# A change to a kernel

A Trainium2 kernel in raw Bass for eight cores. Each change is traced through the code before it is run; then its result is given, and at the end why.

## The inputs

From the reference program:

~~~python
kernel_name = 'mk_prb_d1_jaxref_1024_6d8bc7'
~~~

The reference program's inputs, by name, type and shape, before any split over the cores:

~~~text
L0_attn_x: float32 [8, 4096, 1024]
L0_attn_Wq: float32 [1024, 1024]
L0_attn_Wk: float32 [1024, 1024]
L0_attn_Wv: float32 [1024, 1024]
L0_attn_Wf: float32 [1024, 256]
L0_attn_g_norm_w: float32 [256]
L0_attn_Wo: float32 [1024, 1024]
L0_ffn_W_r: float32 [1024, 1024]
L0_ffn_W_k: float32 [1024, 1024]
L0_ffn_W_v: float32 [1024, 1024]
L0_ffn_mu_r: float32 [1024]
L0_ffn_mu_k: float32 [1024]
~~~

## The kernel

This version passes the check below. Parts that the changes do not touch are left out, as marked.

~~~python
import contextlib
import numpy as np
import ml_dtypes
import concourse.bass as bass
import concourse.mybir as mybir
from concourse.bass_utils import run_bass_kernel_spmd
F32 = mybir.dt.float32
BF16 = mybir.dt.bfloat16
AF = mybir.ActivationFunctionType
ALU = mybir.AluOpType
AX = mybir.AxisListType.X
EPS = 1e-5
SCALE = 0.0625
SEMS = (
    "d_const", "d_x0", "d_x1", "d_F0", "d_F1", "d_out0", "d_out1",
    "d_row", "d_lbc", "d_letc", "d_kT", "d_xT0", "d_xT1", "d_oT0", "d_oT1",
    "d_wq", "d_wk", "d_wrt", "d_wf", "d_wv", "d_wkt", "d_wvt0", "d_wvt1", "d_wo",
    "v_seq",
    "v_init",
    "v_ln",
    "v_mixr", "v_mixk",
# ... lines 22 to 35 left out
    "v_max",
    "v_wvt",
    "v_vf",
    "v_wo",
    "s_seq", "s_rstd", "s_q", "s_k", "s_r", "s_v", "s_kf", "s_ocp", "s_ssq", "s_rms",
    "s_e", "s_l", "s_lam", "s_gate", "s_sme", "s_xT",
    "g_xn", "g_kact",
    "t_q", "t_k", "t_r", "t_v", "t_kf", "t_vf", "t_wo", "t_f", "t_d",
    "t_A", "t_ST", "t_lg", "t_hk", "t_hv", "t_PtT", "t_B", "t_o", "t_xT",
)
EVAC = {"q": "s_q", "k": "s_k", "r": "s_r", "v": "s_v", "kf": "s_kf", "vf": "v_vf", "wo": "v_wo"}
# ... lines 47 to 54 stand in the diff
        order += [("kf", 4 * s + 1)]
        order += [("wo", p + 2), ("wo", p + 3)] if s else []
        order += [("kf", 4 * s + 2), ("kf", 4 * s + 3), ("v", 4 * s + 3)]
        order += [("vf", 4 * s + g) for g in range(4)]
    return order + [("wo", 4 * (ns - 1) + g) for g in range(4)]
class Waits:
    def __init__(self, engine):
        self.engine, self.seen = engine, {}
    def wait_ge(self, sem, value):
        if value > self.seen.get(sem, 0):
            self.seen[sem] = value
            self.engine.wait_ge(sem, value)
def build_program(T=4096):
    nc = bass.Bass("TRN2", target_bir_lowering=False, dynamic_dma_scratch_size=4096)
    NCH = T // 128
    NS = T // 256
    x_d = nc.dram_tensor("x", [T, 1024], F32, kind="ExternalInput").ap()
    w_d = {nm: nc.dram_tensor(nm, [1024, 1024], F32, kind="ExternalInput").ap()
           for nm in ("wq", "wk", "wv", "wo", "wrt", "wkt", "wvt")}
    w_d["wf"] = nc.dram_tensor("wf", [1024, 256], F32, kind="ExternalInput").ap()
    mur_d = nc.dram_tensor("mur", [128, 8], F32, kind="ExternalInput").ap()
    muk_d = nc.dram_tensor("muk", [128, 8], F32, kind="ExternalInput").ap()
    gnw_d = nc.dram_tensor("gnw", [256], F32, kind="ExternalInput").ap()
    identb_d = nc.dram_tensor("identb", [128, 128], BF16, kind="ExternalInput").ap()
    mask4_d = nc.dram_tensor("mask4", [128, 512], BF16, kind="ExternalInput").ap()
    utri_d = nc.dram_tensor("utri", [128, 128], BF16, kind="ExternalInput").ap()
    out_d = nc.dram_tensor("out", [T, 1024], F32, kind="ExternalOutput").ap()
    row_d = nc.dram_tensor("lamrow", [2, 512], F32).ap()
    es = contextlib.ExitStack()
    with es:
        def sb(name, shape, dt):
            return es.enter_context(nc.sbuf_tensor(name, shape, dt))
        def ps(name, shape, dt=F32):
            return es.enter_context(nc.psum_tensor(name, shape, dt))
        w_sb = {nm: sb(nm + "_sb", [128, 8192], BF16)
                for nm in ("wq", "wk", "wv", "wo", "wrt", "wkt", "wvt")}
        w_sb["wf"] = sb("wf_sb", [128, 2048], BF16)
        identb = sb("identb_sb", [128, 128], BF16)
        mask4 = sb("mask4_sb", [128, 512], BF16)
        utri = sb("utri_sb", [128, 128], BF16)
        mur = sb("mur_sb", [128, 8], F32)
        muk = sb("muk_sb", [128, 8], F32)
        gn = sb("gn_sb", [128, 256], F32)
        c_eps = sb("c_eps", [128, 1], F32)
        c_one = sb("c_one", [128, 1], F32)
        xnT = [sb("xnT0", [128, 8 * 272], BF16), sb("xnT1", [128, 8 * 272], BF16)]
# ... lines 101 to 108 stand in the diff
        xb = [sb("xb0", [128, 1024], F32), sb("xb1", [128, 1024], F32)]
        F_sb = [sb("F0", [128, 1024], F32), sb("F1", [128, 1024], F32)]
        t_r = sb("t_r", [128, 2048], F32)
        krelu = [sb("krelu0", [128, 512], BF16), sb("krelu1", [128, 512], BF16)]
        t_e = sb("t_e", [128, 512], F32)
        t_l = sb("t_l", [128, 512], F32)
        l_hi = sb("l_hi", [128, 512], BF16)
        l_lo = sb("l_lo", [128, 512], BF16)
        lam = sb("lam", [128, 512], F32)
        linv = sb("linv", [128, 512], F32)
        lbc = sb("lbc", [128, 512], F32)
# ... lines 120 to 122 left out
        kT = sb("kT", [128, 2048], BF16)
# ... lines 124 to 133 left out
        o_bf = [sb("o_bf0", [128, 1024], BF16), sb("o_bf1", [128, 1024], BF16)]
# ... lines 135 to 142 left out
        v3 = sb("v3", [128, 8], F32)
        rstd = sb("rstd", [128, 8], F32)
        osc = sb("osc", [128, 8], F32)
        ssm = sb("ssm", [128, 8], F32)
        negmax = sb("negmax", [128, 2], F32)
        pD = [ps("pD0", [128, 512]), ps("pD1", [128, 512]), ps("pD2", [128, 512])]
        pA = ps("pA", [128, 512])
        pL = ps("pL", [128, 512])
        pO = [ps("pO0", [128, 512]), ps("pO1", [128, 512])]
        pT = ps("pT", [128, 1024], BF16)
        S = {n: es.enter_context(nc.semaphore(n)) for n in SEMS}
# ... lines 154 to 159 stand in the diff
        def _(e):
            w = Waits(e)
            def load_x(s):
                for j in (0, 1):
                    w.wait_ge(S["g_xn"], 2 * (s - 1) + j + 1)
                    c = 2 * s + j
                    e.dma_start(out=xb[j][:], in_=x_d[c * 128:(c + 1) * 128, :]).then_inc(S["d_x%d" % j], 16)
            def last_gates(s):
                w.wait_ge(S["s_lam"], s + 1)
                e.dma_start(out=row_d[s % 2:s % 2 + 1, :], in_=lam[127:128, :]).then_inc(S["d_row"], 16)
                w.wait_ge(S["d_row"], 16 * (s + 1))
# ... lines 171 to 174 left out
                e.dma_start(out=letc[:, (s % 2) * 4:(s % 2) * 4 + 4],
                            in_=row_d[s % 2, :].rearrange("(a p) -> p a", p=128),
                            allow_slow_non_contiguous=True).then_inc(S["d_letc"], 16)
# ... lines 178 to 181 left out
            def tokens_by_feature(c):
                s, j = c // 2, c % 2
                w.wait_ge(S["g_xn"], c + 1)
                w.wait_ge(S["t_v"], 4 * (s - 1))
                w.wait_ge(S["v_mixk"], 9 * (s - 1))
                e.dma_start_transpose(out=xnT3[s % 2][:, :, 16 + j * 128:144 + j * 128],
                                      in_=xn_bf[:, j * 1024:(j + 1) * 1024]).then_inc(S["d_xT%d" % j], 16)
            def out_by_feature(c):
                j = c % 2
                w.wait_ge(S["v_osc"], 4 * c + 4)
                w.wait_ge(S["t_wo"], 2 * (c - 1))
                e.dma_start_transpose(out=oT[j][:].rearrange("p (i t) -> p i t", i=8), in_=o_bf[j][:]
                                      ).then_inc(S["d_oT%d" % j], 16)
            load_x(0)
# ... lines 196 to 214 stand in the diff
                    load_x(s + 2)
                last_gates(s)
                if s > 0:
                    store(2 * s - 2)
                    store(2 * s - 1)
            out_by_feature(2 * NS - 2)
            out_by_feature(2 * NS - 1)
            store(2 * NS - 2)
            store(2 * NS - 1)
            w.wait_ge(S["d_out0"], 16 * NS)
            w.wait_ge(S["d_out1"], 16 * NS)
        @blk.gpsimd
        def _(e):
            w = Waits(e)
            def load_w(nm):
                e.dma_start(out=w_sb[nm][:].rearrange("p (i c) -> p i c", i=8),
                            in_=w_d[nm].rearrange("(i p) c -> p i c", p=128)).then_inc(S["d_" + nm], 16)
# ... lines 232 to 240 stand in the diff
                                    op0=ALU.add, op1=ALU.mult).then_inc(S["g_xn"], 1)
            def square(s, g):
                n = 4 * s + g
                w.wait_ge(S["s_kf"], n + 1)
                w.wait_ge(S["t_vf"], 4 * s)
                e.tensor_tensor(out=kact[:, g * 512:(g + 1) * 512], in0=krelu[n % 2][:],
                                in1=krelu[n % 2][:], op=ALU.mult).then_inc(S["g_kact"], 1)
            def add_x(c):
                j = c % 2
                w.wait_ge(S["v_vf"], 2 * c + 2)
                e.dma_start(out=F_sb[j][:], in_=x_d[c * 128:(c + 1) * 128, :], accum_op=ALU.add
# ... lines 252 to 258 stand in the diff
                e.dma_start(out=w_sb["wvt"][:].rearrange("p (i c) -> p i c", i=8)[:, :, half],
# ... lines 260 to 272 stand in the diff
        def _(e):
            w = Waits(e)
            def free_bank(kind, i):
                n = PLACE[kind, i]
                if n >= 3:
                    before, i3 = ORDER[n - 3]
                    w.wait_ge(S[EVAC[before]], i3 + 1)
            def by_feature(kind, s, g, wt, src):
                free_bank(kind, 4 * s + g)
                bank = bank_of(kind, 4 * s + g)
                for t2 in (0, 1):
# ... lines 284 to 287 left out
                m.then_inc(S["t_" + kind], 1)
            def by_token(kind, i, h2, wt, src, ready=None):
                free_bank(kind, i)
                bank = bank_of(kind, i)
                for d in range(8):
                    if ready is not None:
                        w.wait_ge(ready[0], ready[1] + d // 2 + 1)
                    m = e.matmul(out=bank[:], lhsT=src(d),
                                 rhs=wt[:, d * 1024 + h2 * 512:d * 1024 + h2 * 512 + 512],
                                 start=(d == 0), stop=(d == 7))
# ... lines 298 to 306 stand in the diff
                by_feature("k", s, g, w_sb["wk"], lambda d: xnT3[s % 2][:, d, 16:272])
            def r(s, g):
                w.wait_ge(S["d_wrt"], 16)
                w.wait_ge(S["v_mixr"], 8 * s + 8)
                j = g // 2
                by_token("r", 4 * s + g, g % 2, w_sb["wrt"],
                         lambda d: xr[:, d * 256 + j * 128:d * 256 + j * 128 + 128])
            def v(s, g):
                w.wait_ge(S["d_wv"], 16)
                j = g // 2
                by_token("v", 4 * s + g, g % 2, w_sb["wv"],
                         lambda d: xnT3[s % 2][:, d, 16 + j * 128:144 + j * 128])
            def kf(s, g):
                w.wait_ge(S["d_wkt"], 16)
                w.wait_ge(S["v_mixk"], 9 * s + 8)
                by_feature("kf", s, g, w_sb["wkt"], lambda d: xk[:, d * 256:(d + 1) * 256])
            def vf(s, g):
                w.wait_ge(S["v_wvt"], 2 * (g % 2) + 2)
                j = g // 2
                by_token("vf", 4 * s + g, g % 2, w_sb["wvt"],
                         lambda d: kact[:, d * 256 + j * 128:d * 256 + j * 128 + 128],
                         ready=(S["g_kact"], 4 * s))
            def wo(c, h2):
                w.wait_ge(S["d_wo"], 16)
                w.wait_ge(S["d_oT%d" % (c % 2)], 16 * (c // 2 + 1))
                by_token("wo", 2 * c + h2, h2, w_sb["wo"],
                         lambda d: oT[c % 2][:, d * 128:(d + 1) * 128])
            def gates(s):
                w.wait_ge(S["d_wf"], 16)
                w.wait_ge(S["v_lg"], 2 * s)
                for j in (0, 1):
                    for d in range(8):
                        m = e.matmul(out=pL[:, j * 256:(j + 1) * 256],
                                     lhsT=xnT3[s % 2][:, d, 16 + j * 128:144 + j * 128],
                                     rhs=w_sb["wf"][:, d * 256:(d + 1) * 256],
# ... lines 342 to 345 left out
                w.wait_ge(S["v_hilo"], s + 1)
                e.matmul(out=pL[:], lhsT=utri[:], rhs=l_hi[:], start=True, stop=False)
                e.matmul(out=pL[:], lhsT=utri[:], rhs=l_lo[:], start=False, stop=True).then_inc(S["t_d"], 1)
            def scores(c):
                s, j = c // 2, c % 2
                w.wait_ge(S["s_k"], 4 * s + 4)
                if j == 0:
                    w.wait_ge(S["v_bm"], c)
                else:
                    w.wait_ge(S["v_am"], c)
# ... lines 356 to 367 stand in the diff
                                    identity=identb[:])
                m.then_inc(S["t_ST"], 1)
            def logits(c):
                s, j = c // 2, c % 2
                w.wait_ge(S["v_am"], c + 1)
                w.wait_ge(S["v_Sp"], s + 1)
                w.wait_ge(S["v_Hbf"], c)
                if j == 0:
                    w.wait_ge(S["s_lam"], s + 1)
                else:
                    w.wait_ge(S["v_lg"], c)
                for h in range(4):
                    lg = pL[:, j * 256 + h * 64:j * 256 + h * 64 + 64]
                    e.matmul(out=lg, lhsT=Am[j][:, h * 128:(h + 1) * 128],
# ... lines 382 to 388 stand in the diff
            def updates(c):
                s, j = c // 2, c % 2
                w.wait_ge(S["d_kT"], 16 * (s + 1))
                w.wait_ge(S["v_Sp"], s + 1)
                w.wait_ge(S["s_v"], 4 * s + 2 * j + 2)
                w.wait_ge(S["s_ocp"], 2 * c)
                for h in range(4):
                    for ii in (0, 1):
                        m = e.matmul(out=pO[0][:, (ii * 4 + h) * 64:(ii * 4 + h) * 64 + 64],
                                     lhsT=kT[:, (4 * h + 2 * ii + j) * 128:(4 * h + 2 * ii + j) * 128 + 128],
# ... lines 399 to 408 left out
            def weights_by_slot(c):
# ... lines 410 to 413 left out
                for n in (0, 1):
                    m = e.transpose(out=pT[:, n * 128:(n + 1) * 128], in_=Pt[j][:, n * 128:(n + 1) * 128],
                                    identity=identb[:])
                m.then_inc(S["t_PtT"], 1)
            def token_weights(c):
                s, j = c // 2, c % 2
                w.wait_ge(S["v_PtT"], 2 * c + 2)
                w.wait_ge(S["v_ST"], s + 1)
                if j == 0:
                    w.wait_ge(S["v_am"], c + 2)
                else:
                    w.wait_ge(S["v_bm"], c)
                for n in (0, 1):
                    m = e.matmul(out=pA[:, n * 256:(n + 1) * 256],
                                 lhsT=ST[:, (2 * j + n) * 128:(2 * j + n) * 128 + 128],
                                 rhs=PtTz[j][:, n * 256:(n + 1) * 256], start=True, stop=True)
                m.then_inc(S["t_B"], 1)
            def read_out(c):
                s, j = c // 2, c % 2
                w.wait_ge(S["v_bm"], c + 1)
                w.wait_ge(S["v_Hv"], 2 * c)
                w.wait_ge(S["v_G"], c + 1)
                w.wait_ge(S["v_Gv"], 2 * c + 2)
                for h in range(4):
                    region = pO[h // 2][:, (h % 2) * 256:(h % 2) * 256 + 256]
                    e.matmul(out=region, lhsT=Bm[:, h * 128:(h + 1) * 128],
                             rhs=v_sb[:, j * 1024 + h * 256:j * 1024 + h * 256 + 256],
                             start=True, stop=False)
                    m = e.matmul(out=region, lhsT=PtTz[j][:, h * 128:(h + 1) * 128],
                                 rhs=Hv[:, (h // 2) * 256:(h // 2) * 256 + 256], start=False, stop=True)
                    if h % 2 == 1:
                        m.then_inc(S["t_o"], 1)
            def first_tokens(c):
                w.wait_ge(S["d_const"], 16 * 6)
                w.wait_ge(S["g_xn"], c + 1)
# ... lines 449 to 477 stand in the diff
                v(s, 1)
                v(s, 2)
                decays(s)
                scores(c1)
                kf(s, 0)
                if old:
                    wo(c0 - 2, 0)
                    wo(c0 - 2, 1)
                slots_by_slot(s)
                kf(s, 1)
                if old:
                    wo(c0 - 1, 0)
                    wo(c0 - 1, 1)
# ... lines 491 to 497 left out
                token_weights(c0)
                vf(s, 1)
                read_out(c0)
# ... lines 501 to 503 left out
            last = 2 * NS - 1
            updates(last)
            weights_by_slot(last)
            token_weights(last)
            read_out(last)
            for c in (last - 1, last):
                wo(c, 0)
                wo(c, 1)
        @blk.vector
        def _(e):
            w = Waits(e)
            step = [0]
            def seq(inst):
                step[0] += 1
                inst.then_inc(S["v_seq"], 1)
            def after():
                w.wait_ge(S["v_seq"], step[0])
            def norm_stats(s):
                w.wait_ge(S["g_xn"], 2 * s)
                w.wait_ge(S["s_rstd"], s)
                for j in (0, 1):
                    w.wait_ge(S["d_x%d" % j], 16 * (s + 1))
                    for b in (0, 1):
                        seq(e.bn_stats(out=bst[:, 12 * j + 6 * b:12 * j + 6 * b + 6],
                                       in_=xb[j][:, b * 512:(b + 1) * 512]))
                after()
                for j in (0, 1):
                    seq(e.bn_aggr(out=mv[:, 2 * j:2 * j + 2], in_=bst[:, 12 * j:12 * j + 12]))
                after()
                e.tensor_scalar_mul(out=negm[:], in0=mv[:].rearrange("p (j n) -> p j n", j=2)[:, :, 0],
                                    scalar1=-1.0).then_inc(S["v_ln"], 1)
            def weights(c):
# ... lines 536 to 538 left out
                e.tensor_tensor(out=Pt[j][:], in0=sm_e[j], in1=lam[:, j * 256:(j + 1) * 256],
                                op=ALU.mult).then_inc(S["v_pt"], 1)
            def weights_by_slot(c):
# ... lines 542 to 544 left out
                for p in (0, 1):
                    dst = PtTz[j][p * 64:p * 64 + 64, :].rearrange("q (n t) -> q n t", n=4)[:, p::2, :]
                    m = e.tensor_copy(out=dst, in_=pT[p * 64:p * 64 + 64, 0:256].rearrange(
                        "q (n t) -> q n t", n=2))
                    m.then_inc(S["v_PtT"], 1)
            def mask_b(c):
                w.wait_ge(S["t_B"], c + 1)
                w.wait_ge(S["t_o"], 2 * c)
                e.scalar_tensor_tensor(out=Bm[:], in0=pA[:], scalar=-1.0, in1=mask4[:],
                                       op0=ALU.mult, op1=ALU.mult).then_inc(S["v_bm"], 1)
            def mask_a(c):
                j = c % 2
                w.wait_ge(S["t_A"], c + 1)
                w.wait_ge(S["t_lg"], c - 1)
                e.scalar_tensor_tensor(out=Am[j][:], in0=pA[:], scalar=-SCALE, in1=mask4[:],
                                       op0=ALU.mult, op1=ALU.mult).then_inc(S["v_am"], 1)
            def key_state(c):
                w.wait_ge(S["t_hk"], c + 1)
                w.wait_ge(S["v_Hbf"], c)
                e.tensor_tensor(out=G[:], in0=pO[0][:], in1=G[:], op=ALU.add).then_inc(S["v_G"], 1)
            def key_decay(c):
# ... lines 566 to 568 left out
                g3 = G[:].rearrange("p (ii m) -> p ii m", ii=2)
                seq(e.tensor_tensor(out=g3, in0=g3, in1=lbc[:, j * 256:(j + 1) * 256].unsqueeze(1)
                                    .to_broadcast([128, 2, 256]), op=ALU.mult))
                after()
                w.wait_ge(S["t_lg"], c + 1)
# ... lines 574 to 577 left out
            def value_state(c):
# ... lines 579 to 581 left out
                w.wait_ge(S["d_letc"], 16 * ((c - 1) // 2 + 1))
                for n in (0, 1):
                    half = slice(n * 256, (n + 1) * 256)
                    m = e.scalar_tensor_tensor(out=Gv[:, half], in0=Gv[:, half], scalar=last_gate(c + 3, n),
                                               in1=pO[1][:, half], op0=ALU.mult, op1=ALU.add)
                    m.then_inc(S["v_Gv"], 1)
            def value_state_bf(c):
                s = c // 2
                w.wait_ge(S["t_o"], 2 * c + 2)
                w.wait_ge(S["d_letc"], 16 * (s + 1))
                w.wait_ge(S["v_Gv"], 2 * c + 2)
                for n in (0, 1):
                    half = slice(n * 256, (n + 1) * 256)
                    m = e.tensor_scalar(out=Hv[:, half], in0=Gv[:, half], scalar1=last_gate(c, n),
                                        scalar2=-1.0, op0=ALU.mult, op1=ALU.mult)
                    m.then_inc(S["v_Hv"], 1)
            def weight_sums(c):
                j = c % 2
                w.wait_ge(S["s_sme"], c + 1)
                seq(e.reduce_sum(out=ssm[:, 4 * j:4 * j + 4],
                                 in_=sm_e[j].rearrange("p (h m) -> p h m", h=4), axis=AX))
                after()
                seq(e.reciprocal(out=rs[:, 4 * j:4 * j + 4], in_=ssm[:, 4 * j:4 * j + 4]))
            def mean_squares(s):
                after()
                seq(e.tensor_tensor(out=v2[:], in0=rs[:], in1=rs[:], op=ALU.mult))
                after()
                w.wait_ge(S["s_ssq"], 8 * s + 8)
                w.wait_ge(S["s_rms"], s)
                e.tensor_tensor(out=v3[:], in0=ssq[:], in1=v2[:], op=ALU.mult).then_inc(S["v_v3"], 1)
            def out_scale(s):
                w.wait_ge(S["s_rms"], s + 1)
                w.wait_ge(S["v_osc"], 8 * s)
                seq(e.tensor_tensor(out=osc[:], in0=rstd[:], in1=rs[:], op=ALU.mult))
                after()
            def normalize_out(c):
                j = c % 2
                for h in range(4):
                    hs = slice(h * 256, (h + 1) * 256)
                    e.scalar_tensor_tensor(out=o_bf[j][:, hs], in0=o_bf[j][:, hs],
# ... lines 622 to 630 stand in the diff
                                    op=ALU.subtract))
                after()
            def mix_r(s, tiles):
                w.wait_ge(S["t_r"], 4 * s)
                for i in tiles:
                    b = i * 256
                    m = e.scalar_tensor_tensor(out=xr[:, b:b + 256], in0=xk[:, b:b + 256],
                                               scalar=mur[:, i:i + 1], in1=xnT3[s % 2][:, i, 15:271],
                                               op0=ALU.mult, op1=ALU.add)
                    m.then_inc(S["v_mixr"], 1)
            def mix_k(s):
                w.wait_ge(S["v_mixr"], 8 * s + 8)
                for i in range(8):
                    b = i * 256
                    e.scalar_tensor_tensor(out=xk[:, b:b + 256], in0=xk[:, b:b + 256],
                                           scalar=muk[:, i:i + 1], in1=xnT3[s % 2][:, i, 15:271],
                                           op0=ALU.mult, op1=ALU.add).then_inc(S["v_mixk"], 1)
                w.wait_ge(S["v_mixk"], 9 * s + 8)
                e.tensor_copy(out=xnT3[1 - s % 2][:, :, 15], in_=xnT3[s % 2][:, :, 271]).then_inc(S["v_mixk"], 1)
            def split_log(s):
                w.wait_ge(S["s_l"], s + 1)
                w.wait_ge(S["t_d"], s)
                seq(e.tensor_copy(out=l_hi[:], in_=t_l[:]))
                after()
                e.tensor_tensor(out=l_lo[:], in0=t_l[:], in1=l_hi[:], op=ALU.subtract
                                ).then_inc(S["v_hilo"], 1)
            def slots(s):
# ... lines 658 to 660 left out
                e.scalar_tensor_tensor(out=Sp[:], in0=t_e[:], scalar=1.0, in1=linv[:],
                                       op0=ALU.subtract, op1=ALU.mult).then_inc(S["v_Sp"], 1)
            def slots_by_slot(s):
                w.wait_ge(S["t_ST"], s + 1)
                w.wait_ge(S["t_B"], 2 * s)
                e.tensor_copy(out=ST[:], in_=pT[:, 0:512]).then_inc(S["v_ST"], 1)
            def logits(c):
                s, j = c // 2, c % 2
                w.wait_ge(S["t_lg"], c + 1)
# ... lines 670 to 672 left out
                e.tensor_tensor(out=sm_lg, in0=pL[:, j * 256:(j + 1) * 256],
                                in1=lam[:, j * 256:(j + 1) * 256], op=ALU.mult).then_inc(S["v_lg"], 1)
# ... lines 675 to 677 left out
            def gated_ffn(s, g):
# ... lines 679 to 682 left out
                e.scalar_tensor_tensor(out=F_sb[g // 2][:, g % 2 * 512:g % 2 * 512 + 512], in0=t_r[:, g * 512:(g + 1) * 512], scalar=1.0,
                                       in1=bank_of("vf", n)[:], op0=ALU.add, op1=ALU.mult
                                       ).then_inc(S["v_vf"], 1)
            def add_attention(c, h2):
# ... lines 687 to 690 left out
                e.tensor_tensor(out=f, in0=bank_of("wo", 2 * c + h2)[:], in1=f, op=ALU.add
                                ).then_inc(S["v_wo"], 1)
            def halve_wvt():
                for h2 in (0, 1):
                    w.wait_ge(S["d_wvt%d" % h2], 16)
                    for n in (0, 1):
                        t = w_sb["wvt"][:].rearrange("p (i c) -> p i c", i=8)[
                            :, n * 4:n * 4 + 4, h2 * 512:(h2 + 1) * 512]
                        e.tensor_scalar_mul(out=t, in0=t, scalar1=0.5).then_inc(S["v_wvt"], 1)
            for t, val in ((c_eps, EPS), (c_one, 1.0), (letc, 0.0), (G, 0.0), (Gv, 0.0), (Hbf, 0.0),
                           (Hv, 0.0), (PtTz[0], 0.0), (PtTz[1], 0.0)):
                seq(e.memset(t[:], val))
            seq(e.memset(xnT3[0][:, :, 15], 0.0))
# ... lines 704 to 709 stand in the diff
                if old:
                    weights(c0 - 1)
                mix_difference(s)
                if old:
                    weights_by_slot(c0 - 1)
                    key_state(c0 - 1)
                    value_state(c0 - 1)
                    key_decay(c0 - 1)
                mix_r(s, range(0, 4))
                if old:
                    mask_b(c0 - 1)
                mix_r(s, range(4, 8))
                if old:
# ... lines 723 to 729 stand in the diff
                    out_scale(s - 1)
                    normalize_out(c0 - 2)
                split_log(s)
                mask_a(c0)
                if old:
                    normalize_out(c0 - 1)
                mask_a(c1)
                slots(s)
                if old:
                    add_attention(c0 - 2, 0)
                    add_attention(c0 - 2, 1)
                slots_by_slot(s)
                if old:
                    add_attention(c0 - 1, 0)
                    add_attention(c0 - 1, 1)
                logits(c0)
                key_state(c0)
                weights(c0)
                value_state(c0)
                weights_by_slot(c0)
                if s == 0:
                    halve_wvt()
# ... lines 752 to 760 left out
            last = 2 * NS - 1
# ... lines 762 to 767 left out
            mean_squares(NS - 1)
            out_scale(NS - 1)
# ... lines 770 to 775 left out
        def _(e):
            w = Waits(e)
            step = [0]
            def seq(inst):
                step[0] += 1
                inst.then_inc(S["s_seq"], 1)
            def after():
                w.wait_ge(S["s_seq"], step[0])
            def norm_rstd(s):
                w.wait_ge(S["v_init"], 1)
                w.wait_ge(S["v_ln"], s + 1)
                w.wait_ge(S["g_xn"], 2 * s)
                seq(e.activation(out=lnr[:], in_=mv[:].rearrange("p (j n) -> p j n", j=2)[:, :, 1],
                                 func=AF.Ln, bias=c_eps[:, 0:1]))
                after()
# ... lines 791 to 804 stand in the diff
                w.wait_ge(S["v_vf"], 4 * s)
                e.activation(out=t_r[:, g * 512:(g + 1) * 512], in_=bank_of("r", 4 * s + g)[:],
                             func=AF.Tanh, scale=0.5).then_inc(S["s_r"], 1)
            def v(s, g):
                w.wait_ge(S["t_v"], 4 * s + g + 1)
                w.wait_ge(S["t_o"], 4 * s)
                e.copy(out=v_sb[:, g * 512:(g + 1) * 512], in_=bank_of("v", 4 * s + g)[:]
                       ).then_inc(S["s_v"], 1)
            def kf(s, g):
                n = 4 * s + g
                w.wait_ge(S["t_kf"], n + 1)
                w.wait_ge(S["g_kact"], n - 1)
                w.wait_ge(S["s_ssq"], 8 * s)
                e.activation(out=krelu[n % 2][:], in_=bank_of("kf", n)[:], func=AF.Relu
# ... lines 819 to 828 left out
            def decays(s):
                w.wait_ge(S["t_d"], s + 1)
                w.wait_ge(S["v_pt"], 2 * s)
                w.wait_ge(S["d_row"], 16 * s)
                seq(e.activation(out=lam[:], in_=pL[:], func=AF.Exp))
                e.activation(out=linv[:], in_=pL[:], func=AF.Exp, scale=-1.0).then_inc(S["s_lam"], 1)
            def softmax_exp(c):
                j = c % 2
                w.wait_ge(S["v_max"], c + 1)
                w.wait_ge(S["v_pt"], c - 1)
                e.activation(out=sm_e[j], in_=sm_lg, func=AF.Exp, bias=negmax[:, j:j + 1]
                             ).then_inc(S["s_sme"], 1)
            def read_out(c):
                j = c % 2
                w.wait_ge(S["d_oT%d" % j], 16 * (c // 2))
                for half in (0, 1):
                    w.wait_ge(S["t_o"], 2 * c + half + 1)
                    e.copy(out=o_bf[j][:, half * 512:(half + 1) * 512], in_=pO[half][:]
                           ).then_inc(S["s_ocp"], 1)
            def squares(c):
                s, j = c // 2, c % 2
                w.wait_ge(S["s_ocp"], 2 * c + 2)
                w.wait_ge(S["v_v3"], s)
                w.wait_ge(S["g_kact"], 4 * s + 4)
                w.wait_ge(S["s_ssq"], 4 * c)
                for h in range(4):
                    hs = slice(h * 256, (h + 1) * 256)
                    e.activation(out=krelu[h // 2][:, h % 2 * 256:h % 2 * 256 + 256], in_=o_bf[j][:, hs], func=AF.Square,
                                 accum_out=ssq[:, 4 * j + h:4 * j + h + 1]).then_inc(S["s_ssq"], 1)
            def out_rstd(s):
                w.wait_ge(S["v_v3"], s + 1)
                w.wait_ge(S["v_osc"], 8 * s)
# ... lines 861 to 890 stand in the diff
                v(s, 2)
                decays(s)
                kf(s, 0)
                kf(s, 1)
                softmax_exp(c0)
                kf(s, 2)
                kf(s, 3)
                v(s, 3)
                read_out(c0)
                softmax_exp(c1)
                squares(c0)
            last = 2 * NS - 1
            read_out(last)
            squares(last)
            out_rstd(NS - 1)
    return nc
def _prep_inputs(inputs):
    f32 = np.float32
    x = np.ascontiguousarray(np.asarray(inputs["L0_attn_x"], dtype=f32))
    com = {
        "wq": np.ascontiguousarray(np.asarray(inputs["L0_attn_Wq"], f32)),
        "wk": np.ascontiguousarray(np.asarray(inputs["L0_attn_Wk"], f32)),
        "wv": np.ascontiguousarray(np.asarray(inputs["L0_attn_Wv"], f32)),
        "wf": np.ascontiguousarray(np.asarray(inputs["L0_attn_Wf"], f32)),
        "wo": np.ascontiguousarray(np.asarray(inputs["L0_attn_Wo"], f32)),
        "wrt": np.ascontiguousarray(np.asarray(inputs["L0_ffn_W_r"], f32).T),
        "wkt": np.ascontiguousarray(np.asarray(inputs["L0_ffn_W_k"], f32).T),
        "wvt": np.ascontiguousarray(np.asarray(inputs["L0_ffn_W_v"], f32).T),
        "mur": np.ascontiguousarray(np.asarray(inputs["L0_ffn_mu_r"], f32).reshape(8, 128).T),
# ... lines 920 to 939 left out
~~~

## The check

Each version is built for the chip and then run in the instruction-level simulator with its race detector on. The run must end, and the outputs must be finite and agree with the reference within bounds. A version can fail by a data race, a semaphore race, a deadlock, NaN or inf, wrong values, a read of memory that it has not written, or a refusal by the build. The simulator fills memory that was never written with NaN and refuses most reads of bytes that still belong to an earlier tile.

## Change 1, to the kernel above

~~~diff
--- before.py
+++ after.py
@@ -47,8 +47,10 @@
 def dense_order(ns):
     order = []
     for s in range(ns):
-        for kind in ("q", "k", "r"):
-            order += [(kind, 4 * s + g) for g in range(4)]
+        for t in {0: (0, 1), 1: ()}.get(s, (s,)):
+            for kind in ("q", "k"):
+                order += [(kind, 4 * t + g) for g in range(4)]
+        order += [("r", 4 * s + g) for g in range(4)]
         p = 4 * (s - 1)
         order += [("v", 4 * s), ("v", 4 * s + 1), ("v", 4 * s + 2), ("kf", 4 * s)]
         order += [("wo", p), ("wo", p + 1)] if s else []
@@ -101,8 +103,8 @@
         xnT3 = [t[:].rearrange("p (i t) -> p i t", i=8) for t in xnT]
         xr = sb("xr", [128, 2048], BF16)
         xk = sb("xk", [128, 2048], BF16)
-        q_sb = sb("q_sb", [128, 2048], BF16)
-        k_sb = sb("k_sb", [128, 2048], BF16)
+        q_buf = sb("q_sb", [128, 2048], BF16)
+        k_buf = sb("k_sb", [128, 2048], BF16)
         v_sb = sb("v_sb", [128, 2048], BF16)
         kact = sb("kact", [128, 2048], BF16)
         xn_bf = sb("xn_bf", [128, 2048], BF16)
@@ -154,6 +156,10 @@
         blk = es.enter_context(nc.Block())
         ORDER = dense_order(NS)
         PLACE = {kg: n for n, kg in enumerate(ORDER)}
+        def q_of(s):
+            return q_buf if s else w_sb["wo"][:, 0:2048]
+        def k_of(s):
+            return k_buf if s else w_sb["wo"][:, 2048:4096]
         def bank_of(kind, i):
             return pD[PLACE[kind, i] % 3]
         @blk.sync
@@ -196,19 +202,18 @@
             for csrc, cdst in [(identb_d, identb), (mur_d, mur), (muk_d, muk), (mask4_d, mask4),
                                (utri_d, utri), (gnw_d.partition_broadcast(128), gn)]:
                 e.dma_start(out=cdst[:], in_=csrc).then_inc(S["d_const"], 16)
-            w.wait_ge(S["d_wq"], 16)
             load_x(1)
             def keys_by_token(s):
                 w.wait_ge(S["s_k"], 4 * s + 4)
                 w.wait_ge(S["t_hk"], 2 * s)
-                e.dma_start_transpose(out=kT[:].rearrange("p (n f) -> p n f", n=16), in_=k_sb[:]
+                e.dma_start_transpose(out=kT[:].rearrange("p (n f) -> p n f", n=16), in_=k_of(s)[:]
                                       ).then_inc(S["d_kT"], 16)
             for s in range(NS):
                 keys_by_token(s)
                 if s > 0:
                     out_by_feature(2 * s - 2)
                     out_by_feature(2 * s - 1)
-                if s + 1 < NS:
+                if 0 < s < NS - 1:
                     tokens_by_feature(2 * s + 2)
                     tokens_by_feature(2 * s + 3)
                 if s + 2 < NS:
@@ -232,9 +237,9 @@
             def normalize(s):
                 w.wait_ge(S["s_rstd"], s + 1)
                 for j in (0, 1):
-                    w.wait_ge(S["d_xT%d" % j], 16 * (s - 1))
-                    if s == 1:
-                        w.wait_ge(S["t_xT"], j + 1)
+                    w.wait_ge(S["d_xT%d" % j], 16 * (s - 2))
+                    if s in (1, 2):
+                        w.wait_ge(S["t_xT"], 2 * (s - 1) + j + 1)
                     w.wait_ge(S["d_x%d" % j], 16 * (s + 1))
                     e.tensor_scalar(out=xn_bf[:, j * 1024:(j + 1) * 1024], in0=xb[j][:],
                                     scalar1=negm[:, j:j + 1], scalar2=lnr[:, j:j + 1],
@@ -252,7 +257,10 @@
                             ).then_inc(S["d_F%d" % j], 16)
             load_w("wq")
             normalize(0)
-            for nm in ("wk", "wrt", "wf", "wv", "wkt"):
+            load_w("wk")
+            load_w("wrt")
+            normalize(1)
+            for nm in ("wf", "wv", "wkt"):
                 load_w(nm)
             for h2 in (0, 1):
                 half = slice(h2 * 512, (h2 + 1) * 512)
@@ -260,13 +268,14 @@
                             in_=w_d["wvt"].rearrange("(i p) c -> p i c", p=128)[:, :, half]
                             ).then_inc(S["d_wvt%d" % h2], 16)
             for s in range(NS):
-                if s + 1 < NS:
+                if 0 < s < NS - 1:
                     normalize(s + 1)
-                if s == 0:
-                    w.wait_ge(S["d_letc"], 16)
-                    load_w("wo")
                 for g in range(4):
                     square(s, g)
+                if s == 0:
+                    w.wait_ge(S["t_lg"], 2)
+                    w.wait_ge(S["d_kT"], 16)
+                    load_w("wo")
                 add_x(2 * s)
                 add_x(2 * s + 1)
         @blk.tensor
@@ -298,9 +307,9 @@
                 m.then_inc(S["t_" + kind], 1)
             def q(s, g):
                 w.wait_ge(S["d_wq"], 16)
-                w.wait_ge(S["s_xT"], 2)
-                w.wait_ge(S["d_xT0"], 16 * s)
-                w.wait_ge(S["d_xT1"], 16 * s)
+                w.wait_ge(S["s_xT"], min(2 * s + 2, 4))
+                w.wait_ge(S["d_xT0"], 16 * (s - 1))
+                w.wait_ge(S["d_xT1"], 16 * (s - 1))
                 by_feature("q", s, g, w_sb["wq"], lambda d: xnT3[s % 2][:, d, 16:272])
             def k(s, g):
                 w.wait_ge(S["d_wk"], 16)
@@ -356,12 +365,12 @@
                 for h in range(4):
                     for ii in (0, 1):
                         o = (2 * h + ii) * 256 + j * 128
-                        m = e.matmul(out=pA[:, h * 128:(h + 1) * 128], lhsT=k_sb[:, o:o + 128],
-                                     rhs=q_sb[:, o:o + 128], start=(ii == 0), stop=(ii == 1))
+                        m = e.matmul(out=pA[:, h * 128:(h + 1) * 128], lhsT=k_of(s)[:, o:o + 128],
+                                     rhs=q_of(s)[:, o:o + 128], start=(ii == 0), stop=(ii == 1))
                 m.then_inc(S["t_A"], 1)
             def slots_by_slot(s):
                 w.wait_ge(S["v_PtT"], 4 * s)
-                w.wait_ge(S["s_xT"], 2)
+                w.wait_ge(S["s_xT"], 4)
                 w.wait_ge(S["v_Sp"], s + 1)
                 for n in range(4):
                     m = e.transpose(out=pT[:, n * 128:(n + 1) * 128], in_=Sp[:, n * 128:(n + 1) * 128],
@@ -382,7 +391,7 @@
                              rhs=Sp[:, j * 256 + h * 64:j * 256 + h * 64 + 64], start=True, stop=False)
                     for ii in (0, 1):
                         o = (2 * h + ii) * 256 + j * 128
-                        m = e.matmul(out=lg, lhsT=q_sb[:, o:o + 128],
+                        m = e.matmul(out=lg, lhsT=q_of(s)[:, o:o + 128],
                                      rhs=Hbf[:, (ii * 4 + h) * 64:(ii * 4 + h) * 64 + 64],
                                      start=False, stop=(ii == 1))
                 m.then_inc(S["t_lg"], 1)
@@ -449,29 +458,45 @@
                 w.wait_ge(S["s_xT"], c)
                 for i in range(8):
                     m = e.transpose(out=pT[:, i * 128:(i + 1) * 128],
-                                    in_=xn_bf[:, c * 1024 + i * 128:c * 1024 + i * 128 + 128],
+                                    in_=xn_bf[:, c % 2 * 1024 + i * 128:c % 2 * 1024 + i * 128 + 128],
                                     identity=identb[:])
                 m.then_inc(S["t_xT"], 1)
             first_tokens(0)
             first_tokens(1)
+            for t in (0, 1):
+                for g in range(4):
+                    q(t, g)
+                for g in range(4):
+                    k(t, g)
+                if t == 0:
+                    first_tokens(2)
+                    first_tokens(3)
             for s in range(NS):
                 c0, c1, old = 2 * s, 2 * s + 1, s > 0
-                q(s, 0)
+                if s > 1:
+                    q(s, 0)
                 if old:
                     updates(c0 - 1)
                     weights_by_slot(c0 - 1)
-                q(s, 1)
-                q(s, 2)
-                if old:
+                if s == 1:
+                    r(s, 0)
+                    r(s, 1)
                     token_weights(c0 - 1)
-                q(s, 3)
-                k(s, 0)
-                if old:
+                    r(s, 2)
                     read_out(c0 - 1)
-                for g in (1, 2, 3):
-                    k(s, g)
-                for g in range(4):
-                    r(s, g)
+                    r(s, 3)
+                elif s > 1:
+                    q(s, 1)
+                    q(s, 2)
+                    token_weights(c0 - 1)
+                    q(s, 3)
+                    k(s, 0)
+                    read_out(c0 - 1)
+                    for g in (1, 2, 3):
+                        k(s, g)
+                if s != 1:
+                    for g in range(4):
+                        r(s, g)
                 gates(s)
                 scores(c0)
                 v(s, 0)
@@ -622,9 +647,9 @@
                                            scalar=osc[:, 4 * j + h:4 * j + h + 1], in1=gn[:],
                                            op0=ALU.mult, op1=ALU.mult).then_inc(S["v_osc"], 1)
             def mix_difference(s):
-                w.wait_ge(S["s_xT"], 2)
-                w.wait_ge(S["d_xT0"], 16 * s)
-                w.wait_ge(S["d_xT1"], 16 * s)
+                w.wait_ge(S["s_xT"], min(2 * s + 2, 4))
+                w.wait_ge(S["d_xT0"], 16 * (s - 1))
+                w.wait_ge(S["d_xT1"], 16 * (s - 1))
                 w.wait_ge(S["t_kf"], 4 * s)
                 seq(e.tensor_tensor(out=xk[:].rearrange("p (i t) -> p i t", i=8),
                                     in0=xnT3[s % 2][:, :, 16:272], in1=xnT3[s % 2][:, :, 15:271],
@@ -704,6 +729,7 @@
             after()
             e.memset(krelu[0][:], 0.0).then_inc(S["v_init"], 1)
             norm_stats(0)
+            norm_stats(1)
             w.wait_ge(S["d_const"], 16 * 6)
             for s in range(NS):
                 c0, c1, old = 2 * s, 2 * s + 1, s > 0
@@ -723,7 +749,7 @@
                     value_state_bf(c0 - 1)
                     weight_sums(c0 - 1)
                 mix_k(s)
-                if s + 1 < NS:
+                if 0 < s < NS - 1:
                     norm_stats(s + 1)
                 if old:
                     mean_squares(s - 1)
@@ -791,14 +817,16 @@
                 e.activation(out=lnr[:], in_=lnr[:], func=AF.Exp, scale=-0.5).then_inc(S["s_rstd"], 1)
             def q(s, g):
                 w.wait_ge(S["t_q"], 4 * s + g + 1)
-                w.wait_ge(S["t_lg"], 2 * s)
-                e.activation(out=q_sb[:, g * 512:(g + 1) * 512], in_=bank_of("q", 4 * s + g)[:],
+                if s > 1:
+                    w.wait_ge(S["t_lg"], 2 * s)
+                e.activation(out=q_of(s)[:, g * 512:(g + 1) * 512], in_=bank_of("q", 4 * s + g)[:],
                              func=AF.Silu).then_inc(S["s_q"], 1)
             def k(s, g):
                 w.wait_ge(S["t_k"], 4 * s + g + 1)
-                w.wait_ge(S["t_A"], 2 * s)
-                w.wait_ge(S["d_kT"], 16 * s)
-                e.activation(out=k_sb[:, g * 512:(g + 1) * 512], in_=bank_of("k", 4 * s + g)[:],
+                if s > 1:
+                    w.wait_ge(S["t_A"], 2 * s)
+                    w.wait_ge(S["d_kT"], 16 * s)
+                e.activation(out=k_of(s)[:, g * 512:(g + 1) * 512], in_=bank_of("k", 4 * s + g)[:],
                              func=AF.Silu).then_inc(S["s_k"], 1)
             def r(s, g):
                 w.wait_ge(S["t_r"], 4 * s + g + 1)
@@ -861,30 +889,47 @@
                 seq(e.activation(out=rstd[:], in_=v3[:], func=AF.Ln, scale=1.0 / 256.0, bias=c_eps[:, 0:1]))
                 after()
                 e.activation(out=rstd[:], in_=rstd[:], func=AF.Exp, scale=-0.5).then_inc(S["s_rms"], 1)
+            def first_tokens(s):
+                for c in (2 * s, 2 * s + 1):
+                    w.wait_ge(S["t_xT"], c + 1)
+                    w.wait_ge(S["v_init"], 1)
+                    e.copy(out=xnT3[s][:, :, 16 + c % 2 * 128:144 + c % 2 * 128],
+                           in_=pT[:].rearrange("p (i t) -> p i t", i=8)).then_inc(S["s_xT"], 1)
             norm_rstd(0)
-            for c in (0, 1):
-                w.wait_ge(S["t_xT"], c + 1)
-                w.wait_ge(S["v_init"], 1)
-                e.copy(out=xnT3[0][:, :, 16 + c * 128:144 + c * 128],
-                       in_=pT[:].rearrange("p (i t) -> p i t", i=8)).then_inc(S["s_xT"], 1)
+            first_tokens(0)
+            for t in (0, 1):
+                for g in range(4):
+                    q(t, g)
+                if t == 0:
+                    norm_rstd(1)
+                for g in range(4):
+                    k(t, g)
+                if t == 0:
+                    first_tokens(1)
             for s in range(NS):
                 c0, c1, old = 2 * s, 2 * s + 1, s > 0
-                for g in range(4):
-                    q(s, g)
-                k(s, 0)
+                if s > 1:
+                    for g in range(4):
+                        q(s, g)
+                    k(s, 0)
+                if s == 1:
+                    r(s, 0)
+                    r(s, 1)
                 if old:
                     read_out(c0 - 1)
-                k(s, 1)
-                k(s, 2)
+                if s > 1:
+                    k(s, 1)
+                    k(s, 2)
                 if old:
                     squares(c0 - 1)
-                k(s, 3)
-                for g in range(4):
+                if s > 1:
+                    k(s, 3)
+                for g in range(2 if s == 1 else 0, 4):
                     r(s, g)
                 if old:
                     out_rstd(s - 1)
                 gate_log(s)
-                if s + 1 < NS:
+                if 0 < s < NS - 1:
                     norm_rstd(s + 1)
                 v(s, 0)
                 v(s, 1)
~~~

### Trace

1. Hunks in order.
- `dense_order`: q and k of s=1 move ahead of r of s=0, and s=1 has none of its own. This touches `pD` banks.
- `q_sb`/`k_sb` become `q_buf`/`k_buf`. `q_of`/`k_of` alias columns 0:4096 of the `wo` weights for s=0.
- Sync: the `d_wq` wait goes, the kT transpose reads `k_of(s)`, and `tokens_by_feature` runs only for `0 < s < NS - 1`.
- Gpsimd: `normalize` has new `d_xT`/`t_xT` counts, `normalize(1)` is hoisted, and the `wo` load follows the squares with waits on `t_lg` and `d_kT`.
- Tensor: q has new waits, scores/logits read `q_of`/`k_of`, `slots_by_slot` waits `s_xT` 4, `first_tokens` indexes `c % 2`, there is a prologue for t=0,1, and s=1 has its own order.
- Vector: `mix_difference` waits change, `norm_stats(1)` is hoisted.
- Scalar: q/k waits apply only for s>1, `first_tokens` is a function, and there is a prologue and new s=1 order.

2. Does the bank order agree with the issue order? ORDER begins q0-3, k0-3, q4-7, k4-7, r0-3. Tensor issues q(0), k(0), q(1), k(1), then `r(0, g)`. Scalar drains in that same order. r(0,0) has place 16, so `free_bank` looks at ORDER[13], which is k5, and waits `s_k` 6. In s=1 r(1,0) is preceded three places back by vf 1, so it waits `v_vf` 2. The orders agree.

3. Are chunks 2 and 3 sound in the prologue? `normalize(1)` overwrites `xn_bf` half j after `t_xT` j+1, which covers `first_tokens(j)`. `norm_stats(1)` waits `g_xn` 2, `s_rstd` 1 and `d_x` 32. `load_x(1)` waits only `g_xn` 1 and 2, which `normalize(0)` gives. Tensor `first_tokens(2)` waits `g_xn` 3 and `s_xT` 2, so `pT` has been copied out by then. Scalar writes `xnT3[1]` columns 16 to 271, while `mix_k(0)` writes column 15, so they are disjoint. Scalar `norm_rstd(1)` stands between q(0) and k(0), before `first_tokens(1)`, so nothing in this chain waits on a later entry of its own queue.

4. Later tokens: `normalize(2)` waits `t_xT` 3 and 4, the last readers of `xn_bf` for s=1. `normalize(3)` waits `d_xT` 16, which is now the first DMA transpose, for s=2. q(2) and `mix_difference(2)` wait `d_xT` 16, the same DMA. The counts shift by one consistently.

5. Does the `wo` alias meet its load? q(0) and k(0) are written by Scalar. Their readers are scores(0), scores(1), logits(0), logits(1) and the kT transpose. `load_w("wo")` waits `t_lg` 2 and `d_kT` 16. The Trainium skill's TensorE page says that matmuls complete in program order, so `t_lg` 2 covers the scores issued earlier. A DMA semaphore at its full 16 means the transpose has landed. `wo` is first consumed after `d_wo` 16. The alias is ordered. `q_buf` and `k_buf` for s=1 are first uses, and s=2 waits `t_lg` 4, `t_A` 4 and `d_kT` 32.

6. Does holding gpsimd on `t_lg` 2 block logits(1)? What stands behind it is add_x(0), add_x(1) and normalize(2), none of which the printed part of s=0 needs. The place of `logits(c1)` on Tensor falls in left-out lines, so this cannot be closed completely, but no printed line makes a cycle.

7. Now the new Tensor order at s=1, with c0 = 2. It issues `updates(1)`, `weights_by_slot(1)`, `r(1, 0)`, `r(1, 1)`, `token_weights(1)`, `r(1, 2)`, `read_out(1)`, `r(1, 3)`. What does `r(1, 0)` wait for? `w.wait_ge(S["v_mixr"], 8 * s + 8)` gives 16. `mix_r` increments `v_mixr` once per tile, 8 per s, so 16 means that all eight tiles of s=1 are done, tiles 4 to 7 among them.

8. Where does Vector produce those tiles? In s=1 its printed order is `weights(1)`, `mix_difference(1)`, `weights_by_slot(1)`, `key_state(1)`, `value_state(1)`, `key_decay(1)`, `mix_r(s, range(0, 4))`, `mask_b(c0 - 1)`, `mix_r(s, range(4, 8))`. The first four tiles bring `v_mixr` to 12. Then `mask_b(1)` waits: `w.wait_ge(S["t_B"], c + 1)`, that is `t_B` 2.

9. Who raises `t_B` to 2? Only `token_weights` increments it, by 1 per chunk with `m.then_inc(S["t_B"], 1)`. `token_weights(0)` in s=0 gives 1. The second comes from `token_weights(1)`, which Tensor now issues after `r(1, 0)` and `r(1, 1)`.

10. Is there an escape? Tensor's queue stops at the wait of `r(1, 0)` with `v_mixr` at 12. Vector's queue stops at `mask_b(1)` with `t_B` at 1. Each engine's sequencer takes its own stream in order, so `token_weights(1)` is never reached. The pull-ahead that the skill describes is for weight loads ahead of running matmuls, not for passing a semaphore wait. No diff hunk moves `mask_b` or `mix_r`; those lines stand as context.

11. Did the old order avoid it? There all q came first, with `token_weights(c0 - 1)` between q(s,2) and q(s,3), so r followed `token_weights`. The s>1 branch keeps that: `token_weights` comes before every r. Only s=1 closes the cycle, and with T=4096 NS is 16, so s=1 always runs.

12. The rest of s=1: `r(1, 2)` before `read_out(1)` waits the same count already seen, and Scalar's `r(1, 0)`, `r(1, 1)` ahead of `read_out(1)` match Tensor's order. Neither adds a way out.

13. Weighing: the prologue, alias and token counts look ordered. The cycle between `r(1, 0)` on `v_mixr` 16 and `mask_b(1)` on `t_B` 2 is certain on every schedule. No race or unwritten read was found before it. The forecast is a deadlock in the second superchunk.

Verdict before the run: it deadlocks (chance of passing: 3 in 100).

### Result

The version deadlocked.

~~~text
DeadlockException: Deadlock detected!
simulate(): machine quiescent with 5 timeline(s) still parked — deadlock:
  Core 0: PE waits for DVE, DVE waits for PE.
  Core 0: PE is stuck at I-1452 (EventSemaphore, just before kernel.py:304): v_mixr (Sem127) is 12 and must be >= 16. DVE I-8931 (TensorScalarPtr, kernel.py:662) would add 1, but comes 2 instructions after I-8929, where DVE is stuck; 115 more instructions would add to it.
  Core 0: DVE is stuck at I-8929 (EventSemaphore, just before kernel.py:578): t_B (Sem180) is 1 and must be >= 2. PE I-1473 (Matmult, kernel.py:436) would add 1, but comes 21 instructions after I-1452, where PE is stuck; 30 more instructions would add to it.
  Core 0: ACT is stuck at I-11345 (EventSemaphore, just before kernel.py:834): t_r (Sem167) is 4 and must be >= 5. PE I-1461 (Matmult, kernel.py:304) would add 1, but comes 9 instructions after I-1452, where PE is stuck; 59 more instructions would add to it.
  Core 0: PL is stuck at I-540 (EventSemaphore, just before kernel.py:244): s_rstd (Sem148) is 2 and must be >= 3. ACT I-11380 (Activation, kernel.py:817) would add 1, but comes 35 instructions after I-11345, where ACT is stuck; 13 more instructions would add to it.
  Core 0: SP is stuck at I-72 (EventSemaphore, just before kernel.py:199): v_osc (Sem137) is 0 and must be >= 4. DVE I-8973 (TensorScalarPtr, kernel.py:646) would add 1, but comes 44 instructions after I-8929, where DVE is stuck; 127 more instructions would add to it.
~~~

## Trying a fix

Steps 7 to 10 found it: PE stuck with `v_mixr` 12 of 16 is `r(1, 0)`, and DVE stuck with `t_B` 1 of 2 is `mask_b(1)`. The repair must issue `token_weights(1)` before every r of s=1; `read_out(1)` can stay, because `mask_b(1)` does not need it.

~~~diff
--- before.py
+++ after.py
@@ -480,7 +480,7 @@
                     weights_by_slot(c0 - 1)
                 if s == 1:
+                    token_weights(c0 - 1)
                     r(s, 0)
                     r(s, 1)
-                    token_weights(c0 - 1)
                     r(s, 2)
                     read_out(c0 - 1)
~~~

`token_weights(1)` needs `v_PtT` 4, which Vector raises before `mask_b(1)`, so `t_B` reaches 2 and the last four `mix_r` tiles follow. The dense order and the Scalar order keep their places, and no count changes. `r(1, 3)` needs only `s_r` 5, which Scalar gives before its `read_out(1)`. The remaining risk is a race or a later cycle that the deadlock hid, in the `wo` alias or the left-out lines; the printed waits seem to cover both. Chance of passing: 88 in 100.

The patched version passed the check.

The run confirms that the patch cures the cycle and that nothing hidden behind it fails the check; the patched version was not run on a chip. The patch gives up `r(1, 0)` and `r(1, 1)` ahead of `token_weights(1)`. The forecast says that the repair must issue `token_weights(1)` before every r of s=1, which is too strong. Moving Vector's `mask_b(c0 - 1)` behind both `mix_r` calls would also break this cycle, because `v_mixr` would reach 16 before the wait for `t_B` 2; that order was not tried. The forecast says that `r(1, 3)` needs only `s_r` 5, but `r` also has `w.wait_ge(S["v_mixr"], 8 * s + 8)`, already met by then.

## Why change 1 failed

An in-order queue cannot wait for a count whose last increments stand, on another queue, behind a wait that only its own later instruction meets. The rule comes from the code and the message. Before the change `token_weights(c0 - 1)` came ahead of every `r(s, g)` of the same loop pass, as the s>1 branch still has it. On a chip these would be the same in-order queues and counts, and the Trainium skill's page on debugging hangs names unsatisfiable semaphore waits as a cause, so a chip would likely hang too (not run).

The trace in hindsight. The forecast was right, and steps 7 to 10 decided it. Step 12 agrees with the message, which shows ACT parked downstream of the pair.

Step 11 holds: in the old order `token_weights(c0 - 1)` stood between `q(s, 2)` and `q(s, 3)`, and every `r` of that s came after all of its q and k. One detail of step 10 is off: the `mask_b` and `mix_r` calls are not context lines of the diff but stand in the listing outside every hunk. They are unchanged all the same, so its conclusion holds.

Step 6 rested on left-out lines for the place of `logits(c1)`. The result settles that Tensor passed s=0, since it parked in s=1 at `r`. The patched version leaves the alias of step 5 as it was, and its pass supports that step in the simulator.

To carry over. When a consumer is moved earlier on one in-order queue, list every wait that its producer's queue must pass before the full count, and check that none needs an instruction now behind the consumer.
